# A change to a kernel

A Trainium2 kernel in raw Bass. Each change is traced through the code before it is run; then its result is given, and at the end why.

## The inputs

From the reference program:

~~~python
kernel_name = 'mk_adj_resnorm_d1_adj_r2_b730fe'
_drawn_inputs = setup_inputs
def setup_inputs(seed: int=0):
    np.random.seed(seed)
    _w = jnp.asarray
    def _rec_inputs():
        import jax
        import jax.numpy as jnp
        _gk = jax.random.key(seed)
        x = -0.001003 + 1 * jax.random.normal(jax.random.fold_in(_gk, 1), (8192, 128), jnp.float32)
        _w = (1.0 + jnp.arange(8192, dtype=jnp.float32)) ** (-0.5)
        _w = _w / _w.mean()
        _pij = jnp.clip(0.000488281 * _w[:, None] * _w[None, :], 0.0, 1.0)
        _a = jax.random.uniform(jax.random.fold_in(_gk, 2), (8192, 8192)) < _pij
        _af = _a.astype(jnp.float32)
        _af = _af * jax.random.uniform(jax.random.fold_in(_gk, 3), (8192, 8192), jnp.float32, 0.05, 0.999999)
        adj = _af
        return (x, adj)
    x, adj = _rec_inputs()
    def _L0_gnn_setup():
        import jax, jax.numpy as jnp
        import numpy as np
        N = 3072
        HID = 128
        T = 350
        DENSITY = 0.05
        key = jax.random.key(seed)
        k1, k2, k3, k4, k5, k6 = jax.random.split(key, 6)
        h = jax.random.normal(k1, (N, HID), dtype=jnp.float32)
        a = jax.random.uniform(k2, (N, N), dtype=jnp.float32)
        mask = jax.random.uniform(k3, (N, N)) < DENSITY
        adj = jnp.where(mask, a, 0.0)
        simlar = jax.random.normal(k4, (N, N), dtype=jnp.float32)
        s = 1.0 / np.sqrt(HID)
        W_proj = jax.random.uniform(k5, (HID, HID), minval=-s, maxval=s, dtype=jnp.float32)
        b_proj = jnp.zeros((HID,), dtype=jnp.float32)
        W_gcn = jax.random.uniform(k6, (HID, HID), minval=-s, maxval=s, dtype=jnp.float32)
        b_gcn = jnp.zeros((HID,), dtype=jnp.float32)
        return {'h': h, 'adj': adj, 'simlar': simlar, 'W_proj': W_proj, 'b_proj': b_proj, 'W_gcn': W_gcn, 'b_gcn': b_gcn}
    _L0_gnn_all = _L0_gnn_setup()
    _L0_gnn_in = {k: v for k, v in _L0_gnn_all.items() if k in ('W_proj', 'b_proj', 'W_gcn', 'b_gcn')}
    del _L0_gnn_all
    return {'x': x, 'adj': adj, 'L0_gnn_W_proj': _L0_gnn_in['W_proj'], 'L0_gnn_b_proj': _L0_gnn_in['b_proj'], 'L0_gnn_W_gcn': _L0_gnn_in['W_gcn'], 'L0_gnn_b_gcn': _L0_gnn_in['b_gcn']}
def setup_inputs(seed=0):
    import zlib
    import numpy as np
    out = dict(_drawn_inputs(seed))
    spreads = {'L0_gnn_b_proj': (0.0, 0.1), 'L0_gnn_b_gcn': (0.0, 0.1)}
    factors = {}
    for name, (base, spread) in spreads.items():
        noise = np.random.default_rng([zlib.crc32(name.encode()), seed]).standard_normal(out[name].shape)
        drawn = base * np.exp(spread * noise) if base else spread * noise
        out[name] = jnp.asarray(drawn.astype(out[name].dtype))
    for name, factor in factors.items():
        out[name] = (out[name] * factor).astype(out[name].dtype)
    return out
~~~

## The kernel

This version passes the check below.

~~~python
from contextlib import ExitStack
import concourse.bass as bass
import concourse.mybir as mybir
from concourse.alu_op_type import AluOpType as ALU
F32 = mybir.dt.float32
BF16 = mybir.dt.bfloat16
I32 = mybir.dt.int32
ACT = mybir.ActivationFunctionType
AX = mybir.AxisListType
TOP = 350
EPS = 1e-5
D = 128
GROUP = 512
TILES = GROUP // D
CHUNK = 1024
QUARTER = CHUNK // 4
WIDE = 2 * CHUNK
RUN = WIDE // 4
BLOCKS = CHUNK // D
STRIPS = GROUP // 32
FEW = STRIPS // TILES
HALF = GROUP // 2
A_RING = 3
T_RING = 4
SYNC_ROWS = 1
FOLD_ROWS = 4
FOLDS = 128 // FOLD_ROWS
PRE_BEHIND, G_BEHIND = 2, 7
LARGEST = 3.4028234663852886e38
FIRST_TANH = 17
G_EARLY = 13
LEAD = 2
WARM = 10
STEP_BITS = 30
def build(nc, x, adj, w_proj, b_proj, w_gcn, b_gcn, eye, same_row, same_fold, fold, out):
    N = x.shape[0]
    GROUPS = N // GROUP
    CHUNKS = N // CHUNK
    WIDES = N // WIDE
    ROW_TILES = N // D
    ALL = GROUPS * CHUNKS
    ALL_WIDE = GROUPS * WIDES
    LAST = ALL - CHUNKS
    RELU_AT, TURN_AT, FINISH_AT = CHUNKS // 4 + 1, CHUNKS // 2, 3 * CHUNKS // 4
    X_STEPS = N // GROUP
    COUNTS = (GROUPS - 1) * WIDES
    by_fold = [not (n % WIDES == WIDES - 1) for n in range(COUNTS)]
    fold_index = [by_fold[:n].count(True) for n in range(COUNTS + 1)]
    BY_ACT = 2 * (COUNTS - fold_index[COUNTS])
    PER_TWO = 2 * by_fold[:2 * WIDES].count(False)
    PAIRS = (GROUPS - 1) // 2
    assert BY_ACT > PAIRS * PER_TWO
    assert CHUNKS % 4 == 0 and GROUPS >= 4
    ctx = ExitStack()
    with ctx:
        def sb(name, shape, dt=F32):
            return ctx.enter_context(nc.sbuf_tensor(name, shape, dt))
        def sem(name):
            return ctx.enter_context(nc.semaphore(name))
        a_tiles = sb("a_tiles", [D, A_RING, STRIPS, RUN])
        t_tiles = sb("t_tiles", [D, T_RING, BLOCKS * GROUP])
        g_sb = sb("g_sb", [D, CHUNKS, BLOCKS, D])
        junk_sb = sb("junk", [D, (STRIPS - FEW) * QUARTER // 2])
        junk = junk_sb[:, :].bitcast(BF16).rearrange("p (i n) -> p i n", n=QUARTER)
        x_sb = sb("x_sb", [D, GROUP])
        feat = sb("feat", [D, GROUP])
        y_sb = sb("y_sb", [D, GROUP])
        o_sb = sb("o_sb", [D, GROUP])
        eye_sb = sb("eye_sb", [D, D])
        fold_sb = sb("fold_sb", [D, FOLDS])
        fold_bf = sb("fold_bf", [D, FOLDS], BF16)
        bp_sb = sb("bp_sb", [D, 1])
        bg_sb = sb("bg_sb", [D, 1])
        stats = sb("stats", [D, TILES, 6])
        mean = sb("mean", [D, TILES])
        diff = sb("diff", [D, TILES])
        m2 = sb("m2", [D, TILES])
        var_eps = sb("var_eps", [D, TILES])
        rstd = sb("rstd", [D, TILES])
        minus_half = sb("minus_half", [D, TILES])
        a_count = sb("a_count", [D, CHUNKS, 2])
        f_count = sb("f_count", [D, COUNTS])
        s_count = sb("s_count", [D, BY_ACT])
        bound = sb("bound", [D, 2 + GROUPS - 1 + PAIRS + 1])
        bound_max = sb("bound_max", [D, 3])
        bound_all = sb("bound_all", [1, 3])
        over_i = sb("over_i", [1, 1], I32)
        x_all = g_sb[:, :, :, :].rearrange("p (w u) b d -> p w (u b) d", u=2)
        wp_sb = junk_sb[:, 0:D]
        wg_sb = junk_sb[:, D:2 * D]
        x_t = (feat, y_sb, o_sb, x_sb)
        same_row_sb, same_fold_sb = t_tiles[:, 0, 0:D], t_tiles[:, 0, D:2 * D]
        h2_t = t_tiles[:, T_RING - 1, :].rearrange("p (s m q r) -> p s m q r", s=2, q=4, r=32)
        acc = ctx.enter_context(nc.psum_tensor("acc", [D, 2, GROUP], F32))
        work = ctx.enter_context(nc.psum_tensor("work", [D, 6, GROUP], F32))
        last_acc = (acc[:, (GROUPS - 1) % 2, 0:HALF], work[:, 5, 0:HALF])
        late_banks = (work[:, 4, :], acc[:, 1, :], work[:, 5, :], work[:, 3, :])
        def g_bank(m):
            return acc[:, m % 2, :] if m < X_STEPS - 4 else late_banks[m - X_STEPS + 4]
        warm_set = sem("warm_set")
        eye_loaded = sem("eye_loaded")
        proj_loaded = sem("proj_loaded")
        gcn_loaded = sem("gcn_loaded")
        consts_loaded = sem("consts_loaded")
        same_loaded = sem("same_loaded")
        x_first_loaded = [sem(f"x_first_loaded{q}") for q in range(4)]
        x_wide_loaded = [sem(f"x_wide_loaded{w}") for w in range(1, WIDES)]
        xt_ready = sem("xt_ready")
        xt_copied = sem("xt_copied")
        pre_ready = sem("pre_ready")
        h2_ready = sem("h2_ready")
        g_ready = sem("g_ready")
        g_copied = sem("g_copied")
        half_set = sem("half_set")
        a_half_loaded = [sem(f"a_half_loaded{s}") for s in range(A_RING)]
        a_loaded = [sem(f"a_loaded{s}") for s in range(A_RING)]
        x_loaded = sem("x_loaded")
        cut_ready = sem("cut_ready")
        squared_v = sem("squared_v")
        squared_s = sem("squared_s")
        turned = sem("turned")
        filtered = sem("filtered")
        used = sem("used")
        a_counted = sem("a_counted")
        folded = sem("folded")
        s_counted = sem("s_counted")
        counts_clear = sem("counts_clear")
        f_counted = sem("f_counted")
        fold_ready = sem("fold_ready")
        feat_ready = sem("feat_ready")
        feat_turned = sem("feat_turned")
        y_ready = sem("y_ready")
        stats_ready = sem("stats_ready")
        mv_ready = sem("mv_ready")
        norm_step = sem("norm_step")
        o_ready = sem("o_ready")
        o_stored = sem("o_stored")
        bound_mm = sem("bound_mm")
        bound_step = sem("bound_step")
        bound_turned = sem("bound_turned")
        flag_ready = sem("flag_ready")
        e_loaded = sem("e_loaded")
        e_squared = sem("e_squared")
        e_filtered = sem("e_filtered")
        e_step = sem("e_step")
        e_kept = sem("e_kept")
        e_turned = sem("e_turned")
        e_copied = sem("e_copied")
        e_acc = sem("e_acc")
        e_y = sem("e_y")
        e_mv = sem("e_mv")
        e_pool = sem("e_pool")
        e_out = sem("e_out")
        e_stored = sem("e_stored")
        block = ctx.enter_context(nc.Block())
        out_rows = out.rearrange("(g t p) d -> g p t d", p=D, t=TILES)
        x_rows = x.rearrange("(g t p) d -> g p t d", p=D, t=TILES)
        e_a, e_b = (a_tiles[:, n, :, :].rearrange("p s n -> p (s n)") for n in range(2))
        e_f = t_tiles[:, 0:2, :].rearrange("p s n -> p (s n)")[:, 0:N]
        def wait_slot(engine, n):
            done = n - A_RING + 1
            if done <= COUNTS and by_fold[done - 1]:
                engine.wait_ge(folded, fold_index[done])
            elif done <= COUNTS:
                engine.wait_ge(s_counted, 2 * (done - fold_index[done]))
            else:
                engine.wait_ge(a_counted, 4 * (done - COUNTS))
            engine.wait_ge(turned, 2 * done)
        def wait_landed(engine, n):
            later = n // A_RING
            engine.wait_ge(a_loaded[n % A_RING], 256 + 64 * (4 - SYNC_ROWS) * later)
            if later:
                engine.wait_ge(a_half_loaded[n % A_RING], 64 * SYNC_ROWS * later)
        def slot_pieces(n, rows):
            g, w = divmod(n, WIDES)
            strips = adj[(GROUPS - 1 - g) * GROUP:(GROUPS - g) * GROUP, :].rearrange("(i c) n -> c i n", c=32)
            return [(a_tiles[32 * q + j:32 * q + 32:4, n % A_RING, :, :],
                     strips[j::4, :, w * WIDE + q * RUN:w * WIDE + (q + 1) * RUN]) for j in rows for q in (0, 2, 1, 3)]
        def a_chunk(k):
            low = k % 2 * QUARTER
            return a_tiles[:, k // 2 % A_RING, :, low:low + QUARTER]
        on_vector = [k % 2 == 0 if k < LAST else k < ALL - 1 and k % 4 != 3 for k in range(ALL)]
        def squares_of_kind(k):
            return on_vector[:k + 1].count(on_vector[k])
        def wait_squared(engine, k):
            engine.wait_ge(squared_v if on_vector[k] else squared_s, squares_of_kind(k))
        EXACT_STEPS = 2 + 6 * STEP_BITS + 11
        search_i = sb("search_i", [D, 4], I32)
        thr_i, cand_i, bit_i, ok_i = (search_i[:, n:n + 1] for n in range(4))
        kept_count = sb("kept_count", [D, 2])
        cnt, need = kept_count[:, 0:1], kept_count[:, 1:2]
        def exact_rows(dve, V, moments):
            with dve.Fori(0, ROW_TILES) as t:
                base = t * EXACT_STEPS
                thr_f, cand_f = thr_i[:, :].bitcast(F32), cand_i[:, :].bitcast(F32)
                dve.wait_ge(e_loaded, 48 * t + 48)
                V.scalar_tensor_tensor(e_b, e_a, 0.0, e_a, ALU.max, ALU.mult).then_inc(e_squared, 1)
                dve.wait_ge(e_filtered, t + 1)
                V.memset(thr_i[:, :], 0).then_inc(e_step, 1)
                V.memset(bit_i[:, :], 1 << (STEP_BITS - 1)).then_inc(e_step, 1)
                with dve.Fori(0, STEP_BITS) as b:
                    at = base + 2 + 6 * b
                    dve.wait_ge(e_step, at)
                    V.tensor_tensor(cand_i[:, :], thr_i[:, :], bit_i[:, :], ALU.bitwise_or).then_inc(e_step, 1)
                    dve.wait_ge(e_step, at + 1)
                    V.tensor_scalar(e_f, e_a, cand_f, None, ALU.is_ge, ALU.add, accum_out=cnt[:, :]).then_inc(e_step, 1)
                    dve.wait_ge(e_step, at + 2)
                    V.tensor_scalar(ok_i[:, :], cnt[:, :], float(TOP), -1.0, ALU.is_ge, ALU.mult).then_inc(e_step, 1)
                    dve.wait_ge(e_step, at + 3)
                    V.tensor_tensor(ok_i[:, :], ok_i[:, :], bit_i[:, :], ALU.bitwise_and).then_inc(e_step, 1)
                    dve.wait_ge(e_step, at + 4)
                    V.tensor_tensor(thr_i[:, :], thr_i[:, :], ok_i[:, :], ALU.bitwise_or).then_inc(e_step, 1)
                    V.tensor_single_scalar(bit_i[:, :], bit_i[:, :], 1, ALU.logical_shift_right).then_inc(e_step, 1)
                at = base + 2 + 6 * STEP_BITS
                dve.wait_ge(e_step, at)
                V.tensor_scalar(e_f, e_a, thr_f, None, ALU.is_gt, ALU.add, accum_out=cnt[:, :]).then_inc(e_step, 1)
                dve.wait_ge(e_step, at + 1)
                V.tensor_scalar(need[:, :], cnt[:, :], -1.0, float(TOP), ALU.mult, ALU.add).then_inc(e_step, 1)
                V.tensor_scalar(e_f, e_a, thr_f, None, ALU.is_equal).then_inc(e_step, 1)
                dve.wait_ge(e_step, at + 3)
                V.tensor_tensor_scan(e_b, e_f, e_f, 0.0, ALU.add, ALU.max).then_inc(e_step, 1)
                dve.wait_ge(e_step, at + 4)
                V.scalar_tensor_tensor(e_f, e_b, need[:, :], e_f, ALU.is_le, ALU.mult).then_inc(e_step, 1)
                dve.wait_ge(e_step, at + 5)
                V.scalar_tensor_tensor(e_b, e_a, thr_f, e_f, ALU.is_gt, ALU.add).then_inc(e_step, 1)
                dve.wait_ge(e_step, at + 6)
                for c in range(CHUNKS):
                    w, u = divmod(c, 2)
                    to = e_f[:, c * CHUNK:(c + 1) * CHUNK].rearrange("p (b q r) -> p q b r", q=4, r=32)
                    kept, mask = (e[:, w * WIDE:(w + 1) * WIDE].rearrange("p (q u b r) -> p u q b r", q=4, u=2, r=32)[:, u]
                                  for e in (e_a, e_b))
                    ins = V.tensor_tensor(to, kept, mask, ALU.mult)
                ins.then_inc(e_kept, 1)
                for n in range(ROW_TILES // 4):
                    m = t * (ROW_TILES // 4) + n
                    dve.wait_ge(e_turned, m + 1)
                    if n == 0:
                        dve.wait_ge(e_kept, t + 1)
                    V.tensor_copy(e_b[:, n * GROUP:(n + 1) * GROUP], work[:, n % 2, :]).then_inc(e_copied, 1)
                dve.wait_ge(e_acc, t + 1)
                V.tensor_tensor(feat[:, 0:D], acc[:, 0, 0:D], x_sb[:, D:2 * D], ALU.add).then_inc(e_y, 1)
                dve.wait_ge(e_y, 2 * t + 1)
                V.scalar_tensor_tensor(y_sb[:, 0:D], feat[:, 0:D], 0.0, x_sb[:, 0:D], ALU.max, ALU.add)\
                    .then_inc(e_y, 1)
                dve.wait_ge(e_y, 2 * t + 2)
                V.bn_stats(stats[:, 0, :], y_sb[:, 0:D]).then_inc(e_step, 1)
                moments(e_step, at + 7, slice(0, 1), e_mv)
        @block.sync
        def _(sp):
            for q in range(4):
                at = q * GROUP
                sp.dma_start(x_all[:, 0, q * TILES:(q + 1) * TILES, :],
                             x[at:at + GROUP, :].rearrange("(p t) d -> p t d", t=TILES)).then_inc(x_first_loaded[q], 16)
            for w in range(1, WIDES):
                sp.dma_start(x_all[:, w, :, :].rearrange("p (a t) d -> p a (t d)", t=TILES),
                             x[w * WIDE:(w + 1) * WIDE, :].rearrange("(a p t) d -> p a (t d)", p=D, t=TILES))\
                    .then_inc(x_wide_loaded[w - 1], 16)
            for dst, src in ((bg_sb[:, :], b_gcn.rearrange("(d a) -> d a", a=1)), (fold_sb[:, :], fold)):
                sp.dma_start(dst, src).then_inc(consts_loaded, 16)
            sp.wait_ge(pre_ready, X_STEPS)
            def rows_in_and_out(g):
                if g >= 1:
                    sp.wait_ge(y_ready, g + 2)
                sp.dma_start(x_sb[:, :].rearrange("p (t d) -> p t d", t=TILES), x_rows[GROUPS - 1 - g])\
                    .then_inc(x_loaded, 16)
                if g >= 1:
                    sp.wait_ge(o_ready, g)
                    sp.dma_start(out_rows[GROUPS - g], o_sb[:, :].rearrange("p (t d) -> p t d", t=TILES))\
                        .then_inc(o_stored, 16)
            for n in range(A_RING, ALL_WIDE):
                wait_slot(sp, n)
                for dst, src in slot_pieces(n, range(4 - SYNC_ROWS, 4)):
                    sp.dma_start(dst, src).then_inc(a_half_loaded[n % A_RING], 16)
                g, w = divmod(n, WIDES)
                if w == WIDES // 2 and g >= 1:
                    rows_in_and_out(g - 1)
            sp.wait_ge(used, T_RING + ALL - 3)
            for dst, src in ((same_row_sb, same_row), (same_fold_sb, same_fold)):
                sp.dma_start(dst, src).then_inc(same_loaded, 16)
            rows_in_and_out(GROUPS - 1)
            for half in range(2):
                sp.wait_ge(o_ready, GROUPS + half)
                tiles = slice(2 * half, 2 * half + 2)
                sp.dma_start(out_rows[0, :, tiles, :], o_sb[:, half * HALF:(half + 1) * HALF]
                             .rearrange("p (t d) -> p t d", t=2)).then_inc(o_stored, 16)
            sp.wait_ge(flag_ready, 1)
            over = sp.value_load(over_i[0:1, 0:1])
            with sp.If(over > 0):
                adj_tiles = adj.rearrange("(t p) n -> t p n", p=D)
                x_tiles = x.rearrange("(t p) d -> t p d", p=D)
                with sp.Fori(0, ROW_TILES) as t:
                    sp.wait_ge(e_out, t + 1)
                    sp.dma_start(e_a, adj_tiles[bass.ds(t, 1)].rearrange("a p n -> (a p) n")).then_inc(e_loaded, 16)
                    sp.dma_start(x_sb[:, 0:D], x_tiles[bass.ds(t, 1)].rearrange("a p n -> (a p) n"))\
                        .then_inc(e_loaded, 16)
                    sp.dma_start(x_sb[:, D:2 * D], b_gcn.rearrange("(a d) -> a d", a=1).broadcast_to([D, D]))\
                        .then_inc(e_loaded, 16)
        @block.vector
        def _(dve):
            V = nc.vector
            def finish(g):
                dve.wait_ge(feat_turned, g + 2)
                dve.wait_ge(x_loaded, 16 * (g + 1))
                if g >= 1:
                    dve.wait_ge(o_ready, g)
                V.tensor_tensor(y_sb[:, :], acc[:, g % 2, :], x_sb[:, :], ALU.add).then_inc(y_ready, 1)
                dve.wait_ge(y_ready, g + 3)
                if g >= 1:
                    dve.wait_ge(mv_ready, g)
                for t in range(TILES):
                    V.bn_stats(stats[:, t, :], y_sb[:, t * D:(t + 1) * D]).then_inc(stats_ready, 1)
                moments(stats_ready, (TILES + 4) * g + TILES, slice(0, TILES), mv_ready)
            def moments(step, at, tiles, done):
                half = stats[:, tiles, :]
                dve.wait_ge(step, at)
                V.tensor_tensor(mean[:, tiles], half[:, :, 1], half[:, :, 4], ALU.add).then_inc(step, 1)
                V.tensor_tensor(diff[:, tiles], half[:, :, 1], half[:, :, 4], ALU.subtract).then_inc(step, 1)
                V.tensor_tensor(m2[:, tiles], half[:, :, 2], half[:, :, 5], ALU.add).then_inc(step, 1)
                dve.wait_ge(step, at + 3)
                V.tensor_scalar(mean[:, tiles], mean[:, tiles], 0.5, None, ALU.mult)
                V.scalar_tensor_tensor(diff[:, tiles], diff[:, tiles], 0.25, diff[:, tiles], ALU.mult, ALU.mult)
                V.tensor_scalar(m2[:, tiles], m2[:, tiles], 1.0 / D, EPS, ALU.mult, ALU.add).then_inc(step, 1)
                dve.wait_ge(step, at + 4)
                V.tensor_tensor(var_eps[:, tiles], m2[:, tiles], diff[:, tiles], ALU.add).then_inc(done, 1)
            def square(k):
                a = a_chunk(k)
                wait_landed(dve, k // 2)
                V.scalar_tensor_tensor(a, a, 0.0, a, ALU.max, ALU.mult).then_inc(squared_v, 1)
            def turn(k):
                wait_squared(dve, k)
                dve.wait_ge(used, k + 1)
                if k == T_RING - 1:
                    dve.wait_ge(g_ready, X_STEPS)
                V.transpose(t_tiles[:, k % T_RING, :].rearrange("p (b i r) -> p i b r", i=STRIPS, r=32),
                            a_chunk(k).rearrange("p i (b r) -> p i b r", r=32)).then_inc(turned, 1)
            V.memset(t_tiles[:, T_RING - 1, 0:GROUP // 2], 0.0).then_inc(warm_set, 1)
            V.memset(f_count[:, :], 0.0).then_inc(counts_clear, 1)
            dve.sem_inc(y_ready, 2)
            for k in range(ALL):
                g, c = divmod(k, CHUNKS)
                if on_vector[k]:
                    square(k)
                if k == 0:
                    turn(0)
                    dve.wait_ge(consts_loaded, 32)
                    V.tensor_copy(fold_bf[:, :], fold_sb[:, :]).then_inc(fold_ready, 1)
                elif k >= LAST:
                    turn(k - 1)
                elif k % 2 == 0:
                    turn(k - 1)
                    turn(k)
                if c == FINISH_AT and 1 <= g < GROUPS - 1:
                    finish(g - 1)
            turn(ALL - 1)
            finish(GROUPS - 2)
            STEPS = (TILES + 4) * (GROUPS - 1)
            def add_half(half):
                dve.wait_ge(feat_turned, GROUPS + 1 + half)
                cols = slice(half * HALF, (half + 1) * HALF)
                V.tensor_tensor(y_sb[:, cols], work[:, 2 + half, cols], x_sb[:, cols], ALU.add).then_inc(y_ready, 1)
                dve.wait_ge(y_ready, GROUPS + 2 + half)
                for t in range(2 * half, 2 * half + 2):
                    V.bn_stats(stats[:, t, :], y_sb[:, t * D:(t + 1) * D]).then_inc(stats_ready, 1)
                moments(stats_ready, STEPS + 6 * half + 2, slice(2 * half, 2 * half + 2), mv_ready)
            def scale_half(half):
                dve.wait_ge(norm_step, 2 * GROUPS - 1 + half)
                for t in range(2 * half, 2 * half + 2):
                    ins = V.tensor_scalar(o_sb[:, t * D:(t + 1) * D], y_sb[:, t * D:(t + 1) * D], mean[:, t:t + 1],
                                          rstd[:, t:t + 1], ALU.subtract, ALU.mult)
                ins.then_inc(o_ready, 1)
            dve.wait_ge(x_loaded, 16 * GROUPS)
            dve.wait_ge(o_ready, GROUPS - 1)
            dve.wait_ge(mv_ready, GROUPS - 1)
            dve.wait_ge(bound_mm, 3)
            V.tensor_reduce(bound[:, 0:2], work[:, 4, 0:CHUNKS * 2].rearrange("p (c t) -> p t c", t=2),
                            AX.X, ALU.add).then_inc(bound_step, 1)
            V.tensor_reduce(bound[:, 2:GROUPS + 1], work[:, 4, D:D + COUNTS].rearrange("p (g c) -> p g c", c=WIDES),
                            AX.X, ALU.add).then_inc(bound_step, 1)
            paired = 2 * D + PAIRS * PER_TWO
            V.tensor_reduce(bound[:, GROUPS + 1:GROUPS + 1 + PAIRS], work[:, 4, 2 * D:paired]
                            .rearrange("p (g c) -> p g c", c=PER_TWO), AX.X, ALU.add).then_inc(bound_step, 1)
            V.tensor_reduce(bound[:, GROUPS + 1 + PAIRS:], work[:, 4, paired:2 * D + BY_ACT], AX.X, ALU.add)                .then_inc(bound_step, 1)
            dve.wait_ge(bound_step, 4)
            for t, cols in enumerate((slice(0, 2), slice(2, GROUPS + 1), slice(GROUPS + 1, GROUPS + 2 + PAIRS))):
                V.tensor_reduce(bound_max[:, t:t + 1], bound[:, cols], AX.X, ALU.max).then_inc(bound_step, 1)
            add_half(0)
            dve.wait_ge(bound_turned, 3)
            V.tensor_reduce(bound_all[:, :], work[0:1, 0, 0:3 * D].rearrange("p (t d) -> p t d", t=3), AX.X, ALU.max)\
                .then_inc(bound_step, 1)
            dve.wait_ge(bound_step, 8)
            V.tensor_tensor(bound_all[:, 1:2], bound_all[:, 1:2], bound_all[:, 2:3], ALU.add).then_inc(bound_step, 1)
            dve.wait_ge(bound_step, 9)
            V.tensor_tensor(bound_all[:, 0:1], bound_all[:, 0:1], bound_all[:, 1:2], ALU.max).then_inc(bound_step, 1)
            dve.wait_ge(bound_step, 10)
            V.tensor_scalar(over_i[:, :], bound_all[:, 0:1], TOP + 0.5, None, ALU.is_gt).then_inc(flag_ready, 1)
            add_half(1)
            dve.wait_ge(o_stored, 16 * (GROUPS - 1))
            scale_half(0)
            scale_half(1)
            dve.wait_ge(flag_ready, 1)
            over = dve.value_load(over_i[0:1, 0:1])
            with dve.If(over > 0):
                dve.wait_ge(o_ready, GROUPS + 1)
                exact_rows(dve, V, moments)
        @block.scalar
        def _(act):
            S = nc.scalar
            act.dma_start(eye_sb[:, :], eye).then_inc(eye_loaded, 16)
            act.dma_start(wp_sb[:, :], w_proj).then_inc(proj_loaded, 16)
            act.dma_start(bp_sb[:, :], b_proj.rearrange("(d a) -> d a", a=1)).then_inc(proj_loaded, 16)
            act.dma_start(wg_sb[:, :], w_gcn).then_inc(gcn_loaded, 16)
            act.sem_inc(f_counted, 4)
            def square(k):
                act.wait_ge(cut_ready, squares_of_kind(k))
                S.activation(a_chunk(k), a_chunk(k), ACT.Square).then_inc(squared_s, 1)
            def count_last_group(k):
                c = k - LAST
                wait_squared(act, k)
                for part, strips in enumerate((slice(0, FEW), slice(FEW, STRIPS))):
                    if c + part >= 1:
                        act.wait_ge(a_counted, 2 * c + part)
                    S.activation(junk[:, 0:strips.stop - strips.start, :], a_chunk(k)[:, strips, :], ACT.Sign,
                                 accum_out=a_count[:, c, part:part + 1]).then_inc(a_counted, 1)
            def count_turned(k):
                g, part = k // CHUNKS, k % 2
                act.wait_ge(turned, k + 1)
                S.activation(a_chunk(k), a_chunk(k), ACT.Sign, accum_out=s_count[:, 2 * g + part:2 * g + part + 1])\
                    .then_inc(s_counted, 1)
            def count_folded(n):
                act.wait_ge(folded, fold_index[n] + 1)
                sums = work[:, fold_index[n] % 4, :]
                S.activation(sums, sums, ACT.Sign, accum_out=f_count[:, n:n + 1]).then_inc(f_counted, 1)
            def filter(k):
                act.wait_ge(turned, k + 1)
                t = t_tiles[:, k % T_RING, :]
                S.activation(t, t, ACT.Tanh).then_inc(filtered, 1)
            def relu(g):
                act.wait_ge(used, T_RING + CHUNKS * (g + 1))
                act.wait_ge(feat_turned, g + 1)
                S.activation(feat[:, :], acc[:, g % 2, :], ACT.Relu, bias=bg_sb[:, :]).then_inc(feat_ready, 1)
            g_flat = g_sb[:, :, :, :].rearrange("p c b d -> p (c b d)")
            def copy_g(m):
                act.wait_ge(g_ready, m + 1)
                S.activation(g_flat[:, m * GROUP:(m + 1) * GROUP], g_bank(m), ACT.Copy).then_inc(g_copied, 1)
            for s in range(G_EARLY + G_BEHIND):
                if s < X_STEPS:
                    act.wait_ge(xt_ready, s + 1)
                    if s >= 4:
                        act.wait_ge(pre_ready, s - 3)
                    S.activation(x_t[s % 4][:, :].rearrange("d (p t) -> d p t", t=TILES),
                                 work[:, s % 3, :].rearrange("d (t p) -> d p t", t=TILES), ACT.Copy).then_inc(xt_copied, 1)
                m = s - PRE_BEHIND
                if 0 <= m < X_STEPS:
                    w, q = divmod(m, 4)
                    if m == 0:
                        act.wait_ge(proj_loaded, 32)
                    act.wait_ge(pre_ready, m + 1)
                    if w >= 2:
                        act.wait_ge(g_ready, 4 * (w - 1))
                    S.activation(h2_t[:, w % 2, :, q, :], work[:, 3 + m % 3, :].rearrange("p (m r) -> p m r", r=32),
                                 ACT.Tanh, bias=bp_sb[:, :]).then_inc(h2_ready, 1)
                if s >= G_BEHIND:
                    copy_g(s - G_BEHIND)
                if s == FIRST_TANH:
                    filter(0)
            square(1)
            for m in range(G_EARLY, X_STEPS):
                copy_g(m)
            act.wait_ge(consts_loaded, 32)
            act.wait_ge(counts_clear, 1)
            for k in range(ALL):
                g, c = divmod(k, CHUNKS)
                if LAST <= k:
                    if not on_vector[k]:
                        square(k)
                    if k < ALL - 1:
                        count_last_group(k)
                    if k == LAST + 1 and not by_fold[COUNTS - 1]:
                        count_turned(LAST - 1)
                    filter(k - 1)
                elif k % 2 == 1 and k >= 3:
                    filter(k - 2)
                    if not by_fold[k // 2 - 1]:
                        count_turned(k - 2)
                    square(k)
                    filter(k - 1)
                    if not by_fold[k // 2]:
                        count_turned(k - 1)
                if k % 2 == 1 and 3 <= k <= LAST + 1 and by_fold[(k - 3) // 2]:
                    count_folded((k - 3) // 2)
                if c == RELU_AT and g >= 1:
                    relu(g - 1)
            filter(ALL - 1)
            count_last_group(ALL - 1)
            act.wait_ge(feat_turned, GROUPS)
            for half in range(2):
                act.wait_ge(used, T_RING + ALL + half)
                cols = slice(half * HALF, (half + 1) * HALF)
                S.activation(feat[:, cols], last_acc[half], ACT.Relu, bias=bg_sb[:, :])\
                    .then_inc(feat_ready, 1)
            act.wait_ge(flag_ready, 1)
            over = act.value_load(over_i[0:1, 0:1])
            out_tiles = out.rearrange("(t p) d -> t p d", p=D)
            with act.If(over > 0):
                act.wait_ge(o_stored, 16 * (GROUPS + 1))
                with act.Fori(0, ROW_TILES) as t:
                    act.wait_ge(e_squared, t + 1)
                    S.activation(e_a, e_b, ACT.Tanh).then_inc(e_filtered, 1)
                    act.wait_ge(e_out, t + 2)
                    act.dma_start(out_tiles[bass.ds(t, 1)].rearrange("a p n -> (a p) n"), o_sb[:, 0:D])\
                        .then_inc(e_stored, 16)
                    act.wait_ge(e_stored, 16 * t + 16)
            act.wait_ge(o_stored, 16 * (GROUPS + 1))
        @block.tensor
        def _(pe):
            T = nc.tensor
            pe.sem_inc(used, T_RING)
            pe.sem_inc(feat_turned, 1)
            pe.wait_ge(warm_set, 1)
            clear = t_tiles[:, T_RING - 1, 0:GROUP // 2].bitcast(BF16)
            for n in range(WARM):
                T.matmul(work[:, 5, :], clear[:, 0:D], clear, start=True, stop=True)
            pe.wait_ge(eye_loaded, 16)
            def make_g(m):
                w, n = divmod(m, 4)
                pe.wait_ge(h2_ready, 4 * w + 4)
                if m == 0:
                    pe.wait_ge(gcn_loaded, 16)
                if 2 <= m < X_STEPS - 4:
                    pe.wait_ge(g_copied, m - 1)
                elif m == X_STEPS - 3:
                    pe.wait_ge(g_copied, m - 1)
                for b in range(TILES):
                    rows = h2_t[:, w % 2, n * TILES + b, :, :].rearrange("p q r -> p (q r)")
                    ins = T.matmul(g_bank(m)[:, b * D:(b + 1) * D], rows, wg_sb[:, :], start=True, stop=True)
                ins.then_inc(g_ready, 1)
            for s in range(G_EARLY + G_BEHIND):
                if s < X_STEPS:
                    w, q = divmod(s, 4)
                    if w == 0:
                        pe.wait_ge(x_first_loaded[q], 16)
                    elif q == 0:
                        pe.wait_ge(x_wide_loaded[w - 1], 16)
                    if s >= 3:
                        pe.wait_ge(xt_copied, s - 2)
                    for t in range(TILES):
                        ins = T.transpose(work[:, s % 3, t * D:(t + 1) * D], x_all[:, w, q * TILES + t, :], eye_sb[:, :])
                    ins.then_inc(xt_ready, 1)
                m = s - PRE_BEHIND
                if 0 <= m < X_STEPS:
                    if m == 0:
                        pe.wait_ge(proj_loaded, 32)
                    pe.wait_ge(xt_copied, m + 1)
                    if m >= 3:
                        pe.wait_ge(h2_ready, m - 2)
                    T.matmul(work[:, 3 + m % 3, :], wp_sb[:, :], x_t[m % 4][:, :], start=True, stop=True)\
                        .then_inc(pre_ready, 1)
                if s >= G_BEHIND:
                    make_g(s - G_BEHIND)
            def fold_slot(n):
                wait_squared(pe, 2 * n)
                wait_squared(pe, 2 * n + 1)
                pe.wait_ge(f_counted, fold_index[n] + 1)
                upper = a_tiles[:, n % A_RING, :, :].bitcast(BF16).rearrange("p i (n two) -> p i n two", two=2)
                for i in range(STRIPS):
                    w = i % 4
                    ins = T.matmul(work[32 * w:32 * w + 32, fold_index[n] % 4, :], fold_bf[:, :], upper[:, i, :, 1],
                                   start=(i < 4), stop=(i >= STRIPS - 4))
                ins.then_inc(folded, 1)
            def multiply(k):
                g, c = divmod(k, CHUNKS)
                if c == 0 and g >= 1:
                    pe.wait_ge(y_ready, g + 1)
                pe.wait_ge(filtered, k + 1)
                if k == 0:
                    pe.wait_ge(g_copied, X_STEPS - 5)
                elif k < CHUNKS:
                    pe.wait_ge(g_copied, max(X_STEPS - 5, 2 * c + 2))
                for b in range(BLOCKS):
                    ins = T.matmul(acc[:, g % 2, :], g_sb[:, c, b, :], t_tiles[:, k % T_RING, b * GROUP:(b + 1) * GROUP],
                                   start=(c == 0 and b == 0), stop=(c == CHUNKS - 1 and b == BLOCKS - 1))
                ins.then_inc(used, 1)
            def multiply_half(k, half, low, high):
                c = k % CHUNKS
                pe.wait_ge(filtered, k + 1)
                for b in range(low, high):
                    at = b * GROUP + half * HALF
                    ins = T.matmul(last_acc[half], g_sb[:, c, b, :], t_tiles[:, k % T_RING, at:at + HALF],
                                   start=(c == 0 and b == 0), stop=(c == CHUNKS - 1 and b == BLOCKS - 1))
                if high == BLOCKS:
                    ins.then_inc(used, 1)
            def multiply_last_group(k):
                c = k % CHUNKS
                if c == 0:
                    pe.wait_ge(y_ready, GROUPS)
                pe.wait_ge(filtered, k + 1)
                for b in range(BLOCKS):
                    for half in range(2):
                        at = b * GROUP + half * HALF
                        ins = T.matmul(last_acc[half], g_sb[:, c, b, :], t_tiles[:, k % T_RING, at:at + HALF],
                                       start=(c == 0 and b == 0), stop=False)
                ins.then_inc(used, 1)
            def turn_back_half(half):
                pe.wait_ge(feat_ready, GROUPS + half)
                for t in range(2 * half, 2 * half + 2):
                    ins = T.transpose(work[:, 2 + half, t * D:(t + 1) * D], feat[:, t * D:(t + 1) * D], eye_sb[:, :])
                ins.then_inc(feat_turned, 1)
            def turn_back(g):
                pe.wait_ge(feat_ready, g + 1)
                for t in range(TILES):
                    ins = T.transpose(acc[:, g % 2, t * D:(t + 1) * D], feat[:, t * D:(t + 1) * D], eye_sb[:, :])
                ins.then_inc(feat_turned, 1)
            multiply(0)
            pe.wait_ge(fold_ready, 1)
            fold_slot(0)
            for m in range(G_EARLY, X_STEPS):
                make_g(m)
            for k in range(ALL):
                g, c = divmod(k, CHUNKS)
                if k % 2 == 1 and 1 < k < LAST and by_fold[k // 2]:
                    fold_slot(k // 2)
                if 2 <= k < CHUNKS:
                    multiply(k - 1)
                elif CHUNKS < k < LAST + LEAD:
                    multiply(k - LEAD)
                elif k > CHUNKS:
                    multiply_last_group(k - LEAD)
                if c == TURN_AT and g >= 1:
                    turn_back(g - 1)
            for k in range(ALL - LEAD, ALL - 1):
                multiply_last_group(k)
            multiply_half(ALL - 1, 0, 0, BLOCKS)
            pe.wait_ge(f_counted, 4 + fold_index[COUNTS])
            pe.wait_ge(s_counted, 2 * (COUNTS - fold_index[COUNTS]))
            pe.wait_ge(a_counted, 2 * CHUNKS)
            pe.wait_ge(same_loaded, 32)
            T.matmul(work[:, 4, 0:CHUNKS * 2], same_row_sb, a_count[:, :, :].rearrange("p c t -> p (c t)"),
                     start=True, stop=True).then_inc(bound_mm, 1)
            T.matmul(work[:, 4, D:D + COUNTS], same_fold_sb, f_count[:, :], start=True, stop=True).then_inc(bound_mm, 1)
            T.matmul(work[:, 4, 2 * D:2 * D + BY_ACT], same_row_sb, s_count[:, :], start=True, stop=True)\
                .then_inc(bound_mm, 1)
            multiply_half(ALL - 1, 1, 0, BLOCKS // 2)
            turn_back_half(0)
            pe.wait_ge(bound_step, 7)
            for t in range(3):
                T.transpose(work[0:1, 0, t * D:(t + 1) * D], bound_max[:, t:t + 1], eye_sb[:, :]).then_inc(bound_turned, 1)
            multiply_half(ALL - 1, 1, BLOCKS // 2, BLOCKS)
            turn_back_half(1)
            pe.wait_ge(flag_ready, 1)
            over = pe.value_load(over_i[0:1, 0:1])
            with pe.If(over > 0):
                with pe.Fori(0, ROW_TILES) as t:
                    pe.wait_ge(e_kept, t + 1)
                    for n in range(ROW_TILES // 4):
                        if n >= 2:
                            pe.wait_ge(e_copied, t * (ROW_TILES // 4) + n - 1)
                        for w in range(4):
                            m = 4 * n + w
                            ins = T.transpose(work[:, n % 2, w * D:(w + 1) * D], e_f[:, m * D:(m + 1) * D], eye_sb[:, :])
                        ins.then_inc(e_turned, 1)
                    pe.wait_ge(e_copied, (t + 1) * (ROW_TILES // 4))
                    for n in range(ROW_TILES):
                        c, b = divmod(n, BLOCKS)
                        ins = T.matmul(acc[:, 0, 0:D], e_b[:, n * D:(n + 1) * D], g_sb[:, c, b, :],
                                       start=(n == 0), stop=(n == ROW_TILES - 1))
                    ins.then_inc(e_acc, 1)
        @block.gpsimd
        def _(pool):
            G = nc.gpsimd
            G.memset(minus_half[:, :], -0.5).then_inc(half_set, 1)
            pool.wait_ge(half_set, 1)
            def normalise(g):
                y = y_sb[:, :].rearrange("p (t d) -> p t d", t=TILES)
                o = o_sb[:, :].rearrange("p (t d) -> p t d", t=TILES)
                if g >= 1:
                    pool.wait_ge(o_ready, g)
                    pool.wait_ge(o_stored, 16 * g)
                pool.wait_ge(mv_ready, g + 1)
                G.tensor_tensor(o, y, mean[:, :].unsqueeze(2).broadcast_to([D, TILES, D]), ALU.subtract)\
                    .then_inc(norm_step, 1)
                G.tensor_tensor(rstd[:, :], var_eps[:, :], minus_half[:, :], ALU.pow).then_inc(norm_step, 1)
                pool.wait_ge(norm_step, 2 * g + 2)
                G.tensor_tensor(o, o, rstd[:, :].unsqueeze(2).broadcast_to([D, TILES, D]), ALU.mult).then_inc(o_ready, 1)
            def cut(k):
                a = a_chunk(k)
                wait_landed(pool, k // 2)
                wait_squared(pool, k - 1)
                G.tensor_scalar(a, a, LARGEST, 0.0, ALU.min, ALU.max).then_inc(cut_ready, 1)
            for n in range(ALL_WIDE):
                if n == 0:
                    pool.wait_ge(x_first_loaded[3], 16)
                elif n == A_RING:
                    cut(1)
                if n >= A_RING:
                    if not on_vector[2 * n - 3]:
                        cut(2 * n - 3)
                    wait_slot(pool, n)
                for dst, src in slot_pieces(n, range(4) if n < A_RING else range(4 - SYNC_ROWS)):
                    pool.dma_start(dst, src).then_inc(a_loaded[n % A_RING], 16)
                g, w = divmod(n, WIDES)
                if w == 1 and g >= 2:
                    normalise(g - 2)
            cut(ALL - 1)
            normalise(GROUPS - 2)
            pool.wait_ge(o_ready, GROUPS - 1)
            for half in range(2):
                tiles = slice(2 * half, 2 * half + 2)
                pool.wait_ge(mv_ready, GROUPS + half)
                G.tensor_tensor(rstd[:, tiles], var_eps[:, tiles], minus_half[:, tiles], ALU.pow).then_inc(norm_step, 1)
            pool.wait_ge(flag_ready, 1)
            over = pool.value_load(over_i[0:1, 0:1])
            with pool.If(over > 0):
                pool.wait_ge(o_stored, 16 * (GROUPS + 1))
                pool.sem_inc(e_out, 1)
                with pool.Fori(0, ROW_TILES) as t:
                    pool.wait_ge(e_mv, t + 1)
                    G.tensor_tensor(o_sb[:, 0:D], y_sb[:, 0:D], mean[:, 0:1].broadcast_to([D, D]),
                                    ALU.subtract).then_inc(e_pool, 1)
                    G.tensor_tensor(rstd[:, 0:1], var_eps[:, 0:1], minus_half[:, 0:1], ALU.pow).then_inc(e_pool, 1)
                    pool.wait_ge(e_pool, 2 * t + 2)
                    G.tensor_tensor(o_sb[:, 0:D], o_sb[:, 0:D], rstd[:, 0:1].broadcast_to([D, D]), ALU.mult)\
                        .then_inc(e_out, 1)
_INS = ["x", "adj", "L0_gnn_W_proj", "L0_gnn_b_proj", "L0_gnn_W_gcn", "L0_gnn_b_gcn"]
def kernel(**inputs):
    import numpy as np
    import concourse.bacc as bacc
    from concourse.bass_utils import run_bass_kernel_spmd
    nc = bacc.Bacc("TRN2", target_bir_lowering=False, num_devices=1)
    row = np.arange(D)
    arrays = {f"in_{name}": np.ascontiguousarray(inputs[name]) for name in _INS}
    arrays["in_eye"] = np.eye(D, dtype=np.float32)
    arrays["in_same_row"] = (row[:, None] % 32 == row[None, :] % 32).astype(np.float32)
    folded = 32 // FOLD_ROWS
    arrays["in_same_fold"] = ((row[:, None] // 32 == row[None, :] // 32)
                              & (row[:, None] % folded == row[None, :] % folded)).astype(np.float32)
    arrays["in_fold"] = (row[:, None] // FOLD_ROWS == row[None, :FOLDS]).astype(np.float32)
    args = [nc.dram_tensor(name, a.shape, mybir.dt.from_np(a.dtype), kind="ExternalInput").ap() for name, a in arrays.items()]
    out = nc.dram_tensor("out_dram", arrays["in_x"].shape, F32, kind="ExternalOutput").ap()
    build(nc, *args, out)
    return run_bass_kernel_spmd(nc, [arrays], core_ids=[0]).results[0]["out_dram"]
~~~

## The check

Each version is built for the chip and then run in the instruction-level simulator with its race detector on. The run must end, and the outputs must be finite and agree with the reference within bounds. A version can fail by a data race, a semaphore race, a deadlock, NaN or inf, wrong values, a read of memory that it has not written, or a refusal by the build. The simulator fills memory that was never written with NaN and refuses most reads of bytes that still belong to an earlier tile.

## Change 1, to the kernel above

~~~diff
--- before.py
+++ after.py
@@ -44,7 +44,7 @@
     RELU_AT, TURN_AT, FINISH_AT = CHUNKS // 4 + 1, CHUNKS // 2, 3 * CHUNKS // 4
     X_STEPS = N // GROUP
     COUNTS = (GROUPS - 1) * WIDES
-    by_fold = [not (n % WIDES == WIDES - 1) for n in range(COUNTS)]
+    by_fold = [not (n % 8 in (2, 5, 7)) for n in range(COUNTS)]
     fold_index = [by_fold[:n].count(True) for n in range(COUNTS + 1)]
     BY_ACT = 2 * (COUNTS - fold_index[COUNTS])
     PER_TWO = 2 * by_fold[:2 * WIDES].count(False)
@@ -379,7 +379,8 @@
             paired = 2 * D + PAIRS * PER_TWO
             V.tensor_reduce(bound[:, GROUPS + 1:GROUPS + 1 + PAIRS], work[:, 4, 2 * D:paired]
                             .rearrange("p (g c) -> p g c", c=PER_TWO), AX.X, ALU.add).then_inc(bound_step, 1)
-            V.tensor_reduce(bound[:, GROUPS + 1 + PAIRS:], work[:, 4, paired:2 * D + BY_ACT], AX.X, ALU.add)                .then_inc(bound_step, 1)
+            V.tensor_reduce(bound[:, GROUPS + 1 + PAIRS:], work[:, 4, paired:2 * D + BY_ACT], AX.X, ALU.add)\
+                .then_inc(bound_step, 1)
             dve.wait_ge(bound_step, 4)
             for t, cols in enumerate((slice(0, 2), slice(2, GROUPS + 1), slice(GROUPS + 1, GROUPS + 2 + PAIRS))):
                 V.tensor_reduce(bound_max[:, t:t + 1], bound[:, cols], AX.X, ALU.max).then_inc(bound_step, 1)
@@ -422,10 +423,9 @@
                     S.activation(junk[:, 0:strips.stop - strips.start, :], a_chunk(k)[:, strips, :], ACT.Sign,
                                  accum_out=a_count[:, c, part:part + 1]).then_inc(a_counted, 1)
             def count_turned(k):
-                g, part = k // CHUNKS, k % 2
+                at = 2 * (k // 2 - fold_index[k // 2]) + k % 2
                 act.wait_ge(turned, k + 1)
-                S.activation(a_chunk(k), a_chunk(k), ACT.Sign, accum_out=s_count[:, 2 * g + part:2 * g + part + 1])\
-                    .then_inc(s_counted, 1)
+                S.activation(a_chunk(k), a_chunk(k), ACT.Sign, accum_out=s_count[:, at:at + 1]).then_inc(s_counted, 1)
             def count_folded(n):
                 act.wait_ge(folded, fold_index[n] + 1)
                 sums = work[:, fold_index[n] % 4, :]
~~~

### Trace

1. The hunks in order.
- `by_fold`: which slots n of 0..59 are counted by PE folding and which by ScalarE. It feeds `fold_index`, `BY_ACT`, `PER_TWO`, the width of `s_count`, work bank 4 columns, PSUM banks 0-3 of `work`, and `folded`, `f_counted`, `s_counted`.
- The `bound[:, GROUPS + 1 + PAIRS:]` reduce: only a line break moves.
- `count_turned`: the column of `s_count` becomes `at`; the input and semaphores stay.

2. Constants: GROUPS 16, CHUNKS 8, WIDES 4, COUNTS 60, LAST 120, ALL 128. False slots are n%8 in (2,5,7): seven periods give 21, and n=58 gives one more, so 22. `fold_index[60]`=38, BY_ACT=44 (was 30), PER_TWO=6 (was 4), PAIRS=7. The assertion reads 44 > 42 and holds.

3. Does `at` write every column once? n=2 gives 2*(2-2)=0, so columns 0,1. n=5 has fold_index 4: columns 2,3. n=7 has 5: 4,5. n=58 has 37: 42,43. All 44 are written before the final matmul, which waits `s_counted` 44. Nothing unwritten reaches it.

4. Shapes in bank 4: the third matmul covers columns 256..299, inside 512. The pair reduce reads 256:298 as 7 by 6, into bound 17:24; the last reads 298:300 into column 24 of 25. The f columns 128..187 do not meet them. The matmuls' start flags clear bits, not data, and each is a single group, so earlier results survive.

5. Is every chunk of a false slot counted, and no fold slot? ScalarE at odd k tests `by_fold[k // 2 - 1]` for k-2 and `by_fold[k // 2]` for k-1. For n=2: chunk 4 at k=5, chunk 5 at k=7. For n=58: chunk 116 at 117, chunk 117 at 119. Slot 59 has 59%8=3, so it is now folded; the `LAST + 1` branch is skipped and `count_folded(59)` runs at k=121 instead. PE reaches `fold_slot(59)` at k=119 < LAST. The fold total is 38 and `f_counted` ends at 42, matching PE's wait.

6. Bank reuse: fold j waits `f_counted` >= j+1 with 4 preset, so fold j-4 is counted. Folds are now n=0,1,3,4,6: indices 0..4. Index 4 waits for 5, the count of slot 0. Could index 3 hit bank 3 while `copy_g(15)` reads it? Index 3 is n=4 at PE k=9, and waits for the ScalarE square of chunk 9, queued after that copy; the Trainium skill's PSUM page calls the ScalarE queue strict FIFO, and the completion of that later square is the awaited event. Fold 59 takes bank 1; PE waits for its count before reusing banks 0, 2 and 3 at the end.

7. Can a refill overwrite data in use? `wait_slot(5)`: done=3, false slot, `s_counted` 2 and `turned` 6: both Sign writes are over. `wait_slot(6)`: done=4, slot 3, `folded` 3 = fold_index[4]. `wait_slot(10)`: done=8, slot 7, `s_counted` 6. `wait_slot(62)`: done=60, `folded` 38, `turned` 120; previously this was an s wait, and `fold_slot` itself waits for both squares. In-place Sign waits `turned` k+1, so VectorE has read the chunk.

8. Deadlock? Slot 5 needs ScalarE k=7 up to `count_turned(5)`, ahead of `square(7)`. Its `filter(5)` needs turn(5) at VectorE k=6, whose square needs slot 3, freed by `folded` 1 and `turned` 2. Slot 8 needs chunk 11 counted at k=13, after `relu(0)` at k=11; that needs multiply(7), PE k=9, behind `fold_slot(4)`, whose slot 4 is loaded. At the end `count_folded(59)` waits on PE k=119, which needs ScalarE k=119 only. Slot 63 needs `a_counted` 4, issued before that count at k=121. No ring closes.

9. Does the bound stay sound and below 350? Pairs are eight slots, exactly one mask period, so each six columns belong to two groups, and 56..59 form the remainder. An unfolded slot's `f_count` stays zero from the memset, once `counts_clear` is met. Row degree is about 182/sqrt(row+1). Rows 512-1023 give about 107 entries per sixteen rows; the f part takes about 84%, near 90. Pair rows 1024-2047 give roughly 11+28 in s. Even with spread the sum is near 180. The last group is unchanged, about 255 in its heaviest part. The exact path stays untaken, and a taken one would compute exactly anyway.

10. Nothing found fails. The riskiest access is the refill of slot 59's ring place by n=62, now ordered by `engine.wait_ge(folded, fold_index[done])` together with `turned` 120. The forecast is a pass.

Verdict before the run: it passes the check (chance of passing: 93 in 100).

### Result

The version passed the check.

## Why change 1 passed

A near version read memory that it had not written, or went out of bounds:

~~~text
RuntimeError: Attempt to read data for sbuf tensor s_count (id: 28) accessed memory that's partially uninitialized
~~~

From that version to this one:

~~~diff
--- before.py
+++ after.py
@@ -380,5 +380,6 @@
             V.tensor_reduce(bound[:, GROUPS + 1:GROUPS + 1 + PAIRS], work[:, 4, 2 * D:paired]
                             .rearrange("p (g c) -> p g c", c=PER_TWO), AX.X, ALU.add).then_inc(bound_step, 1)
-            V.tensor_reduce(bound[:, GROUPS + 1 + PAIRS:], work[:, 4, paired:2 * D + BY_ACT], AX.X, ALU.add)                .then_inc(bound_step, 1)
+            V.tensor_reduce(bound[:, GROUPS + 1 + PAIRS:], work[:, 4, paired:2 * D + BY_ACT], AX.X, ALU.add)\
+                .then_inc(bound_step, 1)
             dve.wait_ge(bound_step, 4)
             for t, cols in enumerate((slice(0, 2), slice(2, GROUPS + 1), slice(GROUPS + 1, GROUPS + 2 + PAIRS))):
@@ -423,8 +424,7 @@
                                  accum_out=a_count[:, c, part:part + 1]).then_inc(a_counted, 1)
             def count_turned(k):
-                g, part = k // CHUNKS, k % 2
+                at = 2 * (k // 2 - fold_index[k // 2]) + k % 2
                 act.wait_ge(turned, k + 1)
-                S.activation(a_chunk(k), a_chunk(k), ACT.Sign, accum_out=s_count[:, 2 * g + part:2 * g + part + 1])\
-                    .then_inc(s_counted, 1)
+                S.activation(a_chunk(k), a_chunk(k), ACT.Sign, accum_out=s_count[:, at:at + 1]).then_inc(s_counted, 1)
             def count_folded(n):
                 act.wait_ge(folded, fold_index[n] + 1)
~~~

Widening the mask makes 22 of the 60 slots go through `count_turned`, so `BY_ACT` is 44 and `s_count` has 44 columns. The danger is a column that the final matmul reads over `s_count[:, :]` but no count writes. `at = 2 * (k // 2 - fold_index[k // 2]) + k % 2` ranks each slot among the unfolded ones: slot 2 writes columns 0 and 1, slot 5 writes 2 and 3, slot 7 writes 4 and 5, and slot 58 writes 42 and 43. Every column is written once, and PE waits for `s_counted` 44 before it reads.

The near version kept `2 * g + part`, which fitted one unfolded slot per group. With g from 0 to 14 it reaches only columns 0 to 29, and slots 5 and 7 both write 2 and 3. Columns 30 to 43 stay unwritten, which is the message's "partially uninitialized" `s_count`; the reader is likely that matmul, the only printed one. The semaphore count would still reach 44 there, so waits could not expose the gap.

The rule comes from the check: a version can fail by a read of memory that it has not written. The reduction agrees with the new order as well, since `PER_TWO` is 6 and eight slots are one mask period.

On a chip. No chip run of this version is shown, and a pass in the simulator leaves that open.

The trace in hindsight. The forecast was right. Step 3 decided it: all 44 columns are written before the matmul, exactly what the near version lacked. Step 4's ranges (256:298 and 298:300) and step 7's refill waits recount correctly. Step 8 is false where it says PE k=119 "needs ScalarE k=119 only": `fold_slot(59)` also waits for VectorE's square of chunk 118 and for `f_counted` 38. Neither closes a ring, so the conclusion stands. Step 10 calls the refill of slot 59's place the riskiest access; the near run points to `s_count` coverage instead. The run settles deadlock and ordering in the simulator. Step 9's estimate of the bound, and its claim that the exact path "would compute exactly", are not settled: a pass does not show which path ran.

To carry over. When a mask changes how many items write a table sized from that mask, enumerate the written columns against the full width that is read. A completion semaphore that counts writes cannot show that two of them hit one column.
